# A change to a kernel

A Trainium2 kernel in raw Bass. Each change is traced through the code before it is run; then its result is given, and at the end why.

## The inputs

The reference program's inputs, by name, type and shape:

~~~text
L0_attn_x: float32 [4, 1024, 128]
L0_attn_W_in: float32 [384, 128]
L0_attn_W_out: float32 [128, 192]
L0_attn_conv_w: float32 [192, 1, 3]
L0_attn_conv_b: float32 [192]
L0_attn_dt_w: float32 [192, 192]
L0_attn_dt_b: float32 [192]
L0_attn_A: float32 [192]
L0_attn_Dp: float32 [192]
L0_ffn_gate_w: float32 [8, 128]
L0_ffn_w1: float32 [8, 128, 128]
L0_ffn_b1: float32 [8, 128]
L0_ffn_w2: float32 [8, 128, 128]
L0_ffn_b2: float32 [8, 128]
L0_ffn_w3: float32 [8, 128, 128]
L0_ffn_b3: float32 [8, 128]
L0_ffn_sw1: float32 [128, 128]
L0_ffn_sb1: float32 [128]
L0_ffn_sw2: float32 [128, 128]
L0_ffn_sb2: float32 [128]
L0_ffn_sw3: float32 [128, 128]
L0_ffn_sb3: float32 [128]
~~~

## The kernel

This version passes the check below.

~~~python
from contextlib import ExitStack
import numpy as np
import concourse.bass as bass
from concourse import mybir
ALU = mybir.AluOpType
ACT = mybir.ActivationFunctionType
F32 = mybir.dt.float32
F32R = mybir.dt.float32r
P = 128
T = 512
NCH = T // P
EPS = 1e-5
W0, W1, W2, CB, DTB, AC, DP = range(7)
def build(nc, x, xT, w_in, w_out, w_dt, chan, gate, w1, w3, w2, b1, b3, b2, sb2, out):
    tokens = x.shape[0]
    NB = tokens // T
    DI = w_out.shape[0]
    CR = DI - P
    NE = gate.shape[1]
    NX = NE + 1
    LAST = NB - 1
    rows = (P, CR)
    x_chunks = x.rearrange("(b c p) d -> b p c d", c=NCH, p=P)
    out_chunks = out.rearrange("(b c p) d -> b p c d", c=NCH, p=P)
    with ExitStack() as ctx:
        def sb(name, shape, dt=F32):
            return ctx.enter_context(nc.sbuf_tensor(name, shape, dt))
        def bank(name):
            return ctx.enter_context(nc.psum_tensor(name, [P, T], F32))
        def sem(name):
            return ctx.enter_context(nc.semaphore(name))
        win_raw = sb("win_raw", [P, 2 * DI])
        win_h, win_l = sb("win_h", [P, 2 * DI], F32R), sb("win_l", [P, 2 * DI], F32R)
        wdt_raw = sb("wdt_raw", [P, 2, 2 * P])
        wdt_h, wdt_l = sb("wdt_h", [P, 2, 2 * P], F32R), sb("wdt_l", [P, 2, 2 * P], F32R)
        wout = sb("wout", [P, 2, P])
        cv = sb("cv", [P, 2, 7])
        wgate = sb("wgate", [P, NE])
        w13_raw = sb("w13_raw", [P, 2, NX, P])
        w13_h, w13_l = sb("w13_h", [P, 2, NX, P], F32R), sb("w13_l", [P, 2, NX, P], F32R)
        w2_sb = sb("w2_sb", [P, NX, P])
        b13 = sb("b13", [P, 2, NX])
        b2_raw = sb("b2_raw", [P, P])
        b2_h, b2_l = sb("b2_h", [P, P], F32R), sb("b2_l", [P, P], F32R)
        ident = sb("ident", [P, P])
        pick_raw = sb("pick_raw", [P, NE, P])
        pick = sb("pick", [P, NE, P], F32R)
        zeros = sb("zeros", [P, T])
        group_keep = sb("group_keep", [P, NCH * NE])
        minus_half = sb("minus_half", [P, NCH])
        xw = sb("xw", [P, 2, T + 2])
        xh, xl = sb("xh", [P, 2, T + 2], F32R), sb("xl", [P, 2, T + 2], F32R)
        craw = sb("craw", [P, 2, T + 2])
        tap = sb("tap", [P, 2, T])
        conv = sb("conv", [P, 2, T])
        xconv = sb("xconv", [P, 2, 2, T])
        sz = sb("sz", [P, 2, 2, T])
        xc_h = sb("xc_h", [P, 2, 2, T], F32R)
        xc_l = sb("xc_l", [P, 2, T], F32R)
        mag = sb("mag", [P, 2, T])
        pos = sb("pos", [P, 2, T])
        dt = sb("dt", [P, 2, 2, T])
        ae = sb("ae", [P, 2, 2, T])
        x_tm = sb("x_tm", [P, 2, NCH, P])
        csum = sb("csum", [P, 2, 2, T])
        y = sb("y", [P, 2, T])
        r = sb("r", [P, NCH, P])
        stats = sb("stats", [P, NCH, 6])
        mv = sb("mv", [P, NCH, 2])
        ve = sb("ve", [P, NCH])
        rstd = sb("rstd", [P, NCH])
        x1T = sb("x1T", [P, 2, T])
        x1h, x1l = sb("x1h", [P, 2, T], F32R), sb("x1l", [P, 2, T], F32R)
        lg = sb("lg", [P, NCH, NE])
        top = sb("top", [P, NCH, 8])
        shifted = sb("shifted", [P, NCH, NE])
        ex = sb("ex", [P, NCH, NE])
        above, level, order, wanted = (sb(n, [P, NCH, NE]) for n in ("above", "level", "order", "wanted"))
        n_above = sb("n_above", [P, NCH])
        den, rden = sb("den", [P, NCH]), sb("rden", [P, NCH])
        comb = sb("comb", [P, NCH, P])
        cT = sb("cT", [P, 2, T], F32R)
        s_act = sb("s_act", [P, 2, T])
        hu = sb("hu", [P, 2, T])
        h = sb("h", [P, 3, T])
        fin = sb("fin", [P, T])
        stats2 = sb("stats2", [P, NCH, 6])
        mv2 = sb("mv2", [P, NCH, 2])
        ve2 = sb("ve2", [P, NCH])
        rstd2 = sb("rstd2", [P, NCH])
        neg_mean = sb("neg_mean", [P, NCH])
        shift2 = sb("shift2", [P, NCH])
        o_tm = sb("o_tm", [P, 2, NCH, P])
        bG, bU, bC, bY, m0, m1, m2, m3 = (bank(n) for n in ("bG", "bU", "bC", "bY", "m0", "m1", "m2", "m3"))
        ld_win, ld_small, ld_wdt, ld_wout, ld_w13, ld_w2, ld_b2 = (
            sem(n) for n in ("ld_win", "ld_small", "ld_wdt", "ld_wout", "ld_w13", "ld_w2", "ld_b2"))
        z_window, z_pool, z_dve = sem("z_window"), sem("z_pool"), sem("z_dve")
        c_ident, c_pickraw = sem("c_ident"), sem("c_pickraw")
        c_winh, c_winl, c_wdth, c_wdtl, c_w13h, c_w13l, c_pick, c_b2h, c_b2l = (
            sem(n) for n in ("c_winh", "c_winl", "c_wdth", "c_wdtl", "c_w13h", "c_w13l", "c_pick", "c_b2h", "c_b2l"))
        xw_in = [sem("xw_in0"), sem("xw_in1")]
        x_in = [sem("x_in0"), sem("x_in1")]
        o_out = [sem("o_out0"), sem("o_out1")]
        (f_xh, f_xl, f_proj, f_raw, f_cv, f_sx, f_lowA, f_lowC, f_B, f_szC, f_szA, f_dtm, f_v, f_e, f_L, f_dt,
         f_ae) = (
            sem(n) for n in ("f_xh", "f_xl", "f_proj", "f_raw", "f_cv", "f_sx", "f_lowA", "f_lowC", "f_B", "f_szC",
                             "f_szA", "f_dtm", "f_v", "f_e", "f_L", "f_dt", "f_ae"))
        (s_wd, s_g, s_cs, s_y1, s_y2, s_y, s_op, s_r, s_bn, s_mv, s_ve, s_rs, s_x1, s_xt, s_x1h, s_x1l, s_lg,
         s_l, s_d, s_ex, s_gate, s_cc, s_ct, s_cT) = (
            sem(n) for n in ("s_wd", "s_g", "s_cs", "s_y1", "s_y2", "s_y", "s_op", "s_r", "s_bn", "s_mv", "s_ve",
                             "s_rs", "s_x1", "s_xt", "s_x1h", "s_x1l", "s_lg", "s_l", "s_d", "s_ex", "s_gate",
                             "s_cc", "s_ct", "s_cT"))
        (e_g, e_u, e_cb, e_s, e_hu, e_h, e_y, e_yd, e_f, n_t, n_bn, n_mv, n_ve, n_rs, n_sh, n_o) = (
            sem(n) for n in ("e_g", "e_u", "e_cb", "e_s", "e_hu", "e_h", "e_y", "e_yd", "e_f", "n_t", "n_bn",
                             "n_mv", "n_ve", "n_rs", "n_sh", "n_o"))
        def wait(eng, s, v):
            if not (isinstance(v, int) and v <= 0):
                eng.wait_ge(s, v)
        block = ctx.enter_context(nc.Block())
        @block.sync
        def _(sp):
            sp.dma_start(win_raw[:], w_in).then_inc(ld_win, 16)
            def load_window(j):
                p = j % 2
                wait(sp, f_xl, j - 1)
                if j == 0 or j == 1:
                    sp.wait_ge(z_window, 1)
                if p == 0:
                    dst, src = xw[:, p, 1:T + 2], xT[:, j * T:(j + 1) * T + 1]
                else:
                    dst, src = xw[:, p, 0:T + 1], xT[:, j * T - 1:(j + 1) * T]
                sp.dma_start(dst, src).then_inc(xw_in[p], 16)
            load_window(0)
            sp.dma_start(cv[:, 0, :], chan[0:P, :]).then_inc(ld_small, 16)
            sp.dma_start(cv[0:CR, 1, :], chan[P:DI, :]).then_inc(ld_small, 16)
            sp.dma_start(b13[:, 0, :], b1).then_inc(ld_small, 16)
            sp.dma_start(b13[:, 1, :], b3).then_inc(ld_small, 16)
            sp.wait_ge(z_dve, 1)
            sp.dma_start(wdt_raw[:, 0, 0:DI], w_dt[0:P, :]).then_inc(ld_wdt, 16)
            sp.dma_start(wdt_raw[0:CR, 1, 0:DI], w_dt[P:DI, :]).then_inc(ld_wdt, 16)
            sp.dma_start(wdt_raw[CR:2 * CR, 1, 0:DI], w_dt[P:DI, :]).then_inc(ld_wdt, 16)
            sp.dma_start(wout[:, 0, :], w_out[0:P, :]).then_inc(ld_wout, 16)
            sp.dma_start(wout[0:CR, 1, :], w_out[P:DI, :]).then_inc(ld_wout, 16)
            sp.dma_start(wgate[:], gate).then_inc(ld_wout, 16)
            load_window(1)
            for j in range(2):
                sp.dma_start(x_tm[:, j], x_chunks[j]).then_inc(x_in[j], 16)
            sp.dma_start(w13_raw[:, 0], w1).then_inc(ld_w13, 16)
            sp.dma_start(w13_raw[:, 1], w3).then_inc(ld_w13, 16)
            sp.dma_start(w2_sb[:], w2).then_inc(ld_w2, 16)
            sp.wait_ge(z_pool, 1)
            sp.dma_start(b2_raw[0:NE, :], b2).then_inc(ld_b2, 16)
            sp.dma_start(b2_raw[NE:2 * NE, :], b2).then_inc(ld_b2, 16)
            sp.dma_start(b2_raw[2 * NE:2 * NE + 1, :], sb2).then_inc(ld_b2, 16)
            for s in range(NB + 3):
                j = s + 2
                if j < NB:
                    load_window(j)
                j = s + 1
                if 2 <= j < NB:
                    wait(sp, s_r, j - 1)
                    sp.dma_start(x_tm[:, j % 2], x_chunks[j]).then_inc(x_in[j % 2], 16)
                j = s - 3
                if j >= 0:
                    sp.wait_ge(n_o, j + 1)
                    sp.dma_start(out_chunks[j], o_tm[:, j % 2]).then_inc(o_out[j % 2], 16)
            for p in range(2):
                sp.wait_ge(o_out[p], 16 * NB // 2)
        @block.tensor
        def _(pe):
            def mm3(dst, wh, wl, mh, ml, start=True, stop=True):
                pe.matmul(dst, wh, mh, start=start, stop=False)
                pe.matmul(dst, wh, ml, start=False, stop=False)
                return pe.matmul(dst, wl, mh, start=False, stop=stop)
            def f_project(j):
                p = j % 2
                if j == 0:
                    pe.wait_ge(c_winl, 1)
                pe.wait_ge(f_xl, j + 1)
                for t, dst in ((0, m0), (1, m1)):
                    wait(pe, f_v, 2 * (j - 1) + t + 1)
                    c = slice(t * P, (t + 1) * P)
                    mm3(dst[:], win_h[:, c], win_l[:, c], xh[:, p, 1:T + 1], xl[:, p, 1:T + 1]).then_inc(f_proj, 1)
                wait(pe, f_szA, j)
                for t in range(2):
                    c = slice(t * P, (t + 1) * P)
                    last = mm3(m2[:, 2 * t:2 * t + 2], win_h[:, c], win_l[:, c],
                               xh[:, p, 0:T + 2:T + 1], xl[:, p, 0:T + 2:T + 1])
                last.then_inc(f_proj, 1)
            def f_project_z(j):
                p = j % 2
                wait(pe, s_l, j)
                pe.wait_ge(f_raw, 2 * j + 2)
                c = slice(2 * P, 3 * P)
                mm3(m2[:], win_h[:, c], win_l[:, c], xh[:, p, 1:T + 1], xl[:, p, 1:T + 1]).then_inc(f_B, 1)
            def f_dt_product(j):
                p = j % 2
                if j == 0:
                    pe.wait_ge(c_wdtl, 1)
                pe.wait_ge(f_sx, 2 * j + 2)
                pe.wait_ge(f_lowA, j + 1)
                pe.wait_ge(f_lowC, j + 1)
                pe.wait_ge(f_szC, j + 1)
                for t, dst in ((0, m0), (1, m1)):
                    c = slice(t * P, (t + 1) * P)
                    mm3(dst[:], wdt_h[:, 0, c], wdt_l[:, 0, c], xc_h[:, p, 0], xc_l[:, p], stop=False)
                    pe.matmul(dst[:], wdt_h[:, 1, c], xc_h[:, p, 1], start=False, stop=False)
                    pe.matmul(dst[:], wdt_l[:, 1, c], xc_h[:, p, 1], start=False, stop=True).then_inc(f_dtm, 1)
            def s_project(j):
                pe.wait_ge(s_y, 2 * j + 2)
                pe.wait_ge(f_raw, min(2 * (j + 2), 2 * NB))
                if j == 0:
                    pe.wait_ge(ld_wout, 48)
                for c in range(NCH):
                    k = slice(c * P, (c + 1) * P)
                    pe.matmul(m2[:, k], y[:, 0, k], wout[:, 0, :], start=True, stop=False)
                    last = pe.matmul(m2[:, k], y[:, 1, k], wout[:, 1, :], start=False, stop=True)
                last.then_inc(s_op, 1)
            def s_turn(j):
                pe.wait_ge(s_x1, j + 1)
                wait(pe, n_o, j - 1)
                for c in range(NCH):
                    k = slice(c * P, (c + 1) * P)
                    last = pe.transpose(m3[:, k], r[:, c, :], ident[:])
                last.then_inc(s_xt, 1)
            def s_route(j):
                p = j % 2
                pe.wait_ge(s_x1h, j + 1)
                pe.wait_ge(s_r, j + 1)
                for c in range(NCH):
                    last = pe.matmul(m2[:, c * NE:(c + 1) * NE], x1T[:, p, c * P:(c + 1) * P], wgate[:],
                                     start=True, stop=True)
                last.then_inc(s_lg, 1)
            def s_turn_weights(j):
                pe.wait_ge(s_cc, j + 1)
                for c in range(NCH):
                    k = slice(c * P, (c + 1) * P)
                    last = pe.transpose(m3[:, k], comb[:, c, :], ident[:])
                last.then_inc(s_ct, 1)
            def e_up(j, k):
                p = j % 2
                e = (k - 1) % NX
                if j == 0 and k == 0:
                    pe.wait_ge(c_w13l, 1)
                if k == 0:
                    pe.wait_ge(s_x1l, j + 1)
                wait(pe, e_s, NX * j + k)
                mm3(bG[:], w13_h[:, 0, e], w13_l[:, 0, e], x1h[:, p], x1l[:, p]).then_inc(e_g, 1)
                wait(pe, e_hu, NX * j + k)
                mm3(bU[:], w13_h[:, 1, e], w13_l[:, 1, e], x1h[:, p], x1l[:, p]).then_inc(e_u, 1)
            def e_spread(j, k):
                e = (k - 1) % NX
                if k == 1:
                    pe.wait_ge(s_cT, j + 1)
                    if j == 0:
                        pe.wait_ge(c_pick, 1)
                wait(pe, e_h, NE * j + k - 1)
                pe.matmul(bC[:], pick[:, e], cT[:, j % 2], start=True, stop=True).then_inc(e_cb, 1)
            def e_down(j, k):
                e = (k - 1) % NX
                if k == 0:
                    pe.wait_ge(e_hu, NX * j + 1)
                    wait(pe, e_f, j)
                    if j == 0:
                        pe.wait_ge(ld_w2, 16)
                else:
                    pe.wait_ge(e_h, NE * j + k)
                pe.matmul(bY[:], w2_sb[:, e], h[:, k % 3], start=(k == 0), stop=False).then_inc(e_y, 1)
            def e_bias(j):
                p = j % 2
                if j == 0:
                    pe.wait_ge(c_b2l, 1)
                pe.matmul(bY[:], b2_h[:], cT[:, p], start=False, stop=False)
                pe.matmul(bY[:], b2_l[:], cT[:, p], start=False, stop=True).then_inc(e_yd, 1)
            def n_turn(j):
                pe.wait_ge(e_f, j + 1)
                pe.wait_ge(s_cT, min(j + 2, NB))
                for c in range(NCH):
                    k = slice(c * P, (c + 1) * P)
                    last = pe.transpose(m3[:, k], fin[:, k], ident[:])
                last.then_inc(n_t, 1)
            pe.wait_ge(c_ident, 1)
            for s in range(NB + 3):
                F, S, E, N = s < NB, 1 <= s <= NB, 2 <= s <= NB + 1, s >= 3
                for k in range(NX):
                    if E:
                        e_up(s - 2, k)
                        if k >= 2:
                            e_down(s - 2, k - 2)
                            e_spread(s - 2, k - 1)
                    if k == 0 and N:
                        n_turn(s - 3)
                    if k == 1 and F:
                        f_project(s)
                    if k == 2 and S:
                        s_project(s - 1)
                    if k == 4 and S:
                        s_turn(s - 1)
                    if k == 4 and F:
                        f_dt_product(s)
                    if k == 5 and S:
                        s_route(s - 1)
                    if k == 6 and F:
                        f_project_z(s)
                if E:
                    e_spread(s - 2, 8)
                    e_down(s - 2, 7)
                if S:
                    s_turn_weights(s - 1)
                if E:
                    e_down(s - 2, 8)
                    e_bias(s - 2)
        @block.scalar
        def _(act):
            def split_window(j):
                p = j % 2
                act.wait_ge(xw_in[p], 16 * (j // 2 + 1))
                wait(act, f_B, j - 1)
                act.activation(xh[:, p], xw[:, p], ACT.Copy).then_inc(f_xh, 1)
            def f_taps(j):
                p = j % 2
                if j == 0:
                    act.wait_ge(ld_small, 4 * 16)
                act.wait_ge(f_proj, 3 * j + 3)
                wait(act, f_cv, 4 * j)
                for t, src in ((0, m0), (1, m1)):
                    n = rows[t]
                    act.activation(craw[0:n, t, 1:T + 1], src[0:n, :], ACT.Copy)
                    act.activation(craw[0:n, t, 0:T + 2:T + 1], m2[0:n, 2 * t:2 * t + 2], ACT.Copy)
                    act.activation(tap[0:n, t], src[0:n, :], ACT.Identity, scale=cv[0:n, t, W1:W1 + 1],
                                   bias=cv[0:n, t, CB:CB + 1]).then_inc(f_raw, 1)
                wait(act, s_y, 2 * (j - 1))
                act.activation(sz[0:CR, p, 1], m1[CR:2 * CR, :], ACT.Silu).then_inc(f_szC, 1)
            def f_silu(j):
                p = j % 2
                wait(act, f_dtm, 2 * (j - 1))
                for t in range(2):
                    n = rows[t]
                    act.wait_ge(f_cv, 4 * j + 3 + t)
                    act.activation(xconv[0:n, p, t], conv[0:n, t], ACT.Silu)
                    act.activation(xc_h[0:n, p, t], conv[0:n, t], ACT.Silu).then_inc(f_sx, 1)
            def f_silu_z(j):
                act.wait_ge(f_B, j + 1)
                act.activation(sz[:, j % 2, 0], m2[:], ACT.Silu).then_inc(f_szA, 1)
            def f_parts(j):
                for t, src in ((0, m0), (1, m1)):
                    n, bias = rows[t], cv[0:rows[t], t, DTB:DTB + 1]
                    act.wait_ge(f_dtm, 2 * j + t + 1)
                    wait(act, f_dt, 2 * (j - 1) + t + 1)
                    act.activation(mag[0:n, t], src[0:n, :], ACT.Abs, bias=bias)
                    act.activation(pos[0:n, t], src[0:n, :], ACT.Relu, bias=bias).then_inc(f_v, 1)
            def f_softplus(j):
                p = j % 2
                for t in range(2):
                    n = rows[t]
                    act.wait_ge(f_v, 2 * j + t + 1)
                    act.activation(mag[0:n, t], mag[0:n, t], ACT.Exp, scale=-1.0).then_inc(f_e, 1)
                for t in range(2):
                    n = rows[t]
                    act.wait_ge(f_e, 2 * j + t + 1)
                    act.activation(mag[0:n, t], mag[0:n, t], ACT.Ln, bias=1.0).then_inc(f_L, 1)
            def f_decay(j):
                p = j % 2
                for t in range(2):
                    n = rows[t]
                    act.wait_ge(f_dt, 2 * j + t + 1)
                    act.activation(ae[0:n, p, t], dt[0:n, p, t], ACT.Exp,
                                   scale=cv[0:n, t, AC:AC + 1]).then_inc(f_ae, 1)
            def s_exp(j):
                act.wait_ge(s_d, j + 1)
                act.activation(ex[:], shifted[:], ACT.Exp).then_inc(s_ex, 1)
            def n_norm(j):
                p = j % 2
                act.wait_ge(n_sh, j + 1)
                wait(act, o_out[p], 16 * (j // 2))
                for c in range(NCH):
                    last = act.activation(o_tm[:, p, c], m3[:, c * P:(c + 1) * P], ACT.Identity,
                                          scale=rstd2[:, c:c + 1], bias=shift2[:, c:c + 1])
                last.then_inc(n_o, 1)
            def s_copy(j):
                p = j % 2
                act.wait_ge(s_xt, j + 1)
                wait(act, e_f, j - 1)
                act.activation(x1T[:, p], m3[:], ACT.Copy)
                act.activation(x1h[:, p], m3[:], ACT.Copy).then_inc(s_x1h, 1)
            def s_copy_weights(j):
                p = j % 2
                act.wait_ge(s_ct, j + 1)
                wait(act, e_yd, j - 1)
                act.activation(cT[:, p], m3[:], ACT.Copy).then_inc(s_cT, 1)
            def e_silu(j, k):
                e = (k - 1) % NX
                act.wait_ge(e_g, NX * j + k + 1)
                wait(act, e_hu, NX * j + k - 1)
                act.activation(s_act[:, k % 2], bG[:], ACT.Silu, bias=b13[:, 0, e:e + 1]).then_inc(e_s, 1)
            act.wait_ge(ld_win, 16)
            act.activation(win_h[:], win_raw[:], ACT.Copy).then_inc(c_winh, 1)
            split_window(0)
            for s in range(NB + 3):
                F, S, E, N = s < NB, 1 <= s <= NB, 2 <= s <= NB + 1, s >= 3
                for k in range(NX):
                    if E:
                        e_silu(s - 2, k)
                    if k == 1 and F:
                        f_taps(s)
                    if k == 1 and N:
                        n_norm(s - 3)
                    if k == 2 and F:
                        f_silu(s)
                    if k == 4 and S:
                        s_copy(s - 1)
                    if k == 5 and F:
                        f_parts(s)
                    if k == 5 and (F or S):
                        act.preload_act_table_set("natural_log_exp_and_others")
                        if F:
                            f_softplus(s)
                        if S:
                            s_exp(s - 1)
                        if F:
                            f_decay(s)
                    if k == 6 and F:
                        f_silu_z(s)
                    if k == 7 and s + 1 < NB:
                        split_window(s + 1)
                    if s == 0 and k == 3:
                        act.wait_ge(ld_wdt, 48)
                        act.activation(wdt_h[:], wdt_raw[:], ACT.Copy).then_inc(c_wdth, 1)
                if S:
                    s_copy_weights(s - 1)
                if s == 0:
                    act.wait_ge(ld_w13, 32)
                    act.activation(w13_h[:].rearrange("p a e d -> p (a e d)"),
                                   w13_raw[:].rearrange("p a e d -> p (a e d)"), ACT.Copy).then_inc(c_w13h, 1)
                    act.wait_ge(c_pickraw, 2)
                    act.activation(pick[:].rearrange("p e d -> p (e d)"),
                                   pick_raw[:].rearrange("p e d -> p (e d)"), ACT.Copy).then_inc(c_pick, 1)
                    act.wait_ge(ld_b2, 48)
                    act.activation(b2_h[:], b2_raw[:], ACT.Copy).then_inc(c_b2h, 1)
        @block.vector
        def _(dve):
            gates = [0]
            def f_conv(j):
                wait(dve, f_sx, 2 * j)
                for t in range(2):
                    n = rows[t]
                    dve.wait_ge(f_raw, 2 * j + t + 1)
                    wait(dve, f_cv, 4 * j)
                    dve.scalar_tensor_tensor(out=conv[0:n, t], in0=craw[0:n, t, 0:T], scalar=cv[0:n, t, W0:W0 + 1],
                                             in1=tap[0:n, t], op0=ALU.mult, op1=ALU.add).then_inc(f_cv, 1)
                for t in range(2):
                    n = rows[t]
                    dve.wait_ge(f_cv, 4 * j + t + 1)
                    dve.scalar_tensor_tensor(out=conv[0:n, t], in0=craw[0:n, t, 2:T + 2],
                                             scalar=cv[0:n, t, W2:W2 + 1], in1=conv[0:n, t],
                                             op0=ALU.mult, op1=ALU.add).then_inc(f_cv, 1)
            def f_low(j):
                p = j % 2
                dve.wait_ge(f_sx, 2 * j + 2)
                wait(dve, f_dtm, 2 * (j - 1))
                dve.tensor_tensor(xc_h[CR:2 * CR, p, 1], xconv[0:CR, p, 1], xc_h[0:CR, p, 1].bitcast(F32),
                                  ALU.subtract).then_inc(f_lowC, 1)
            def f_soft(j):
                p = j % 2
                for t in range(2):
                    n = rows[t]
                    dve.wait_ge(f_L, 2 * j + t + 1)
                    wait(dve, s_g, 2 * (j - 2) + t + 1)
                    dve.tensor_tensor(dt[0:n, p, t], pos[0:n, t], mag[0:n, t], ALU.add).then_inc(f_dt, 1)
            def s_sum(j, t):
                p, n = j % 2, rows[t]
                dve.wait_ge(s_g, 2 * j + t + 1)
                wait(dve, s_cs, 2 * (j - 1) + t + 1)
                first = 0.0 if p == 0 else csum[0:n, 1 - p, t, T - 1:T]
                dve.tensor_tensor_scan(csum[0:n, p, t], dt[0:n, p, t], zeros[0:n], first,
                                       ALU.add, ALU.add).then_inc(s_cs, 1)
                dve.wait_ge(s_cs, 2 * j + t + 1)
                dve.tensor_tensor(ae[0:n, p, t], csum[0:n, p, t], ae[0:n, p, t], ALU.mult).then_inc(s_y1, 1)
                dve.wait_ge(s_y1, 2 * j + t + 1)
                dve.scalar_tensor_tensor(out=ae[0:n, p, t], in0=xconv[0:n, p, t], scalar=cv[0:n, t, DP:DP + 1],
                                         in1=ae[0:n, p, t], op0=ALU.mult, op1=ALU.add).then_inc(s_y2, 1)
            def s_stats(j):
                p = j % 2
                dve.wait_ge(s_op, j + 1)
                dve.wait_ge(x_in[p], 16 * (j // 2 + 1))
                wait(dve, s_xt, j)
                flat = r[:].rearrange("p c d -> p (c d)")
                dve.tensor_tensor(flat, m2[:], x_tm[:, p].rearrange("p c d -> p (c d)"), ALU.add).then_inc(s_r, 1)
                dve.wait_ge(s_r, j + 1)
                for c in range(NCH):
                    last = dve.bn_stats(stats[:, c], r[:, c])
                last.then_inc(s_bn, 1)
                dve.wait_ge(s_bn, j + 1)
                for c in range(NCH):
                    last = dve.bn_aggr(mv[:, c], stats[:, c])
                last.then_inc(s_mv, 1)
            def s_norm(j):
                dve.wait_ge(s_rs, j + 1)
                for c in range(NCH):
                    last = dve.tensor_scalar(r[:, c], r[:, c], mv[:, c, 0:1], rstd[:, c:c + 1],
                                             ALU.subtract, ALU.mult)
                last.then_inc(s_x1, 1)
            flat = lambda t: t[:].rearrange("p c e -> p (c e)")
            def step(ins):
                gates[0] += 1
                ins.then_inc(s_gate, 1)
                dve.wait_ge(s_gate, gates[0])
            def s_gating(j):
                dve.wait_ge(s_lg, j + 1)
                dve.tensor_copy(flat(lg), m2[:, 0:NCH * NE]).then_inc(s_l, 1)
                dve.wait_ge(s_l, j + 1)
                for c in range(NCH):
                    last = dve.max(top[:, c], lg[:, c])
                step(last)
                best = top[:, :, 0:1].broadcast_to([P, NCH, NE])
                second = top[:, :, 1:2].broadcast_to([P, NCH, NE])
                dve.tensor_tensor(shifted[:], lg[:], best, ALU.subtract).then_inc(s_d, 1)
                dve.tensor_tensor(above[:], lg[:], second, ALU.is_gt)
                dve.tensor_tensor(n_above[:], top[:, :, 0], top[:, :, 1], ALU.is_gt)
                step(dve.tensor_tensor(level[:], lg[:], second, ALU.is_equal))
                step(dve.tensor_tensor_scan(flat(order), group_keep[:], flat(level), 0.0, ALU.mult, ALU.add))
                step(dve.tensor_tensor(order[:], order[:], n_above[:].unsqueeze(2).broadcast_to([P, NCH, NE]), ALU.add))
                step(dve.scalar_tensor_tensor(out=flat(wanted), in0=flat(order), scalar=2.0, in1=flat(level),
                                              op0=ALU.is_le, op1=ALU.mult))
                step(dve.tensor_tensor(wanted[:], wanted[:], above[:], ALU.add))
            def s_gating_end(j):
                dve.wait_ge(s_ex, j + 1)
                dve.tensor_tensor(wanted[:], wanted[:], ex[:], ALU.mult)
                step(dve.tensor_reduce(den[:], ex[:], mybir.AxisListType.X, ALU.add))
                step(dve.reciprocal(rden[:], den[:]))
                step(dve.tensor_tensor(wanted[:], wanted[:], rden[:].unsqueeze(2).broadcast_to([P, NCH, NE]), ALU.mult))
                wait(dve, s_ct, j)
                step(dve.tensor_copy(comb[:, :, 0:NE].bitcast(F32R), wanted[:]))
                dve.tensor_tensor(comb[:, :, NE:2 * NE].bitcast(F32R), wanted[:], comb[:, :, 0:NE],
                                  ALU.subtract).then_inc(s_cc, 1)
            def e_gate(j, k):
                e = (k - 1) % NX
                dve.wait_ge(e_s, NX * j + k + 1)
                dve.wait_ge(e_u, NX * j + k + 1)
                if k == 0:
                    wait(dve, e_y, NX * j - 2)
                else:
                    wait(dve, e_h, NE * j + k - 2)
                dve.scalar_tensor_tensor(out=h[:, 0] if k == 0 else hu[:, k % 2], in0=bU[:],
                                         scalar=b13[:, 1, e:e + 1], in1=s_act[:, k % 2],
                                         op0=ALU.add, op1=ALU.mult).then_inc(e_hu, 1)
            def e_weigh(j, k):
                dve.wait_ge(e_hu, NX * j + k + 1)
                dve.wait_ge(e_cb, NE * j + k)
                wait(dve, e_y, NX * j + k - 2)
                dve.tensor_tensor(h[:, k % 3], hu[:, k % 2], bC[:], ALU.mult).then_inc(e_h, 1)
            def e_sum(j):
                dve.wait_ge(e_yd, j + 1)
                wait(dve, n_t, j)
                dve.tensor_tensor(fin[:], bY[:], x1T[:, j % 2], ALU.add).then_inc(e_f, 1)
            def n_stats(j):
                dve.wait_ge(n_t, j + 1)
                for c in range(NCH):
                    last = dve.bn_stats(stats2[:, c], m3[:, c * P:(c + 1) * P])
                last.then_inc(n_bn, 1)
                dve.wait_ge(n_bn, j + 1)
                for c in range(NCH):
                    last = dve.bn_aggr(mv2[:, c], stats2[:, c])
                last.then_inc(n_mv, 1)
            dve.memset(wdt_raw[:], 0.0)
            dve.memset(wout[:], 0.0).then_inc(z_dve, 1)
            dve.memset(y[CR:P, 1], 0.0)
            dve.memset(zeros[:], 0.0)
            dve.memset(comb[:], 0.0)
            dve.memset(group_keep[:], 1.0).then_inc(z_dve, 1)
            dve.wait_ge(z_dve, 2)
            dve.memset(group_keep[:, 0:NCH * NE:NE], 0.0)
            dve.memset(comb[:, :, 2 * NE:2 * NE + 1], 1.0).then_inc(z_dve, 1)
            dve.wait_ge(c_winh, 1)
            dve.tensor_tensor(win_l[:], win_raw[:], win_h[:].bitcast(F32), ALU.subtract).then_inc(c_winl, 1)
            dve.wait_ge(ld_small, 4 * 16)
            dve.wait_ge(z_dve, 3)
            for s in range(NB + 3):
                F, S, E, N = s < NB, 1 <= s <= NB, 2 <= s <= NB + 1, s >= 3
                if N:
                    e_sum(s - 3)
                for k in range(NX):
                    if E:
                        e_gate(s - 2, k)
                        if k >= 2:
                            e_weigh(s - 2, k - 1)
                    if k == 0 and S:
                        s_sum(s - 1, 0)
                    if k == 0 and N:
                        n_stats(s - 3)
                    if k == 1 and S:
                        s_sum(s - 1, 1)
                    if k == 1 and F:
                        f_conv(s)
                    if k == 2 and F:
                        f_low(s)
                    if k == 3 and S:
                        s_stats(s - 1)
                        s_norm(s - 1)
                    if k == 5 and S:
                        s_gating(s - 1)
                    if k == 5 and F:
                        f_soft(s)
                    if k == 6 and S:
                        s_gating_end(s - 1)
                    if s == 0 and k == 3:
                        dve.wait_ge(c_wdth, 1)
                        dve.tensor_tensor(wdt_l[:], wdt_raw[:], wdt_h[:].bitcast(F32), ALU.subtract).then_inc(c_wdtl, 1)
                if E:
                    e_weigh(s - 2, NE)
        @block.gpsimd
        def _(pool):
            def split_low(j):
                p = j % 2
                pool.wait_ge(f_xh, j + 1)
                wait(pool, f_B, j - 1)
                pool.tensor_tensor(xl[:, p], xw[:, p], xh[:, p].bitcast(F32), ALU.subtract).then_inc(f_xl, 1)
            def f_low(j):
                p = j % 2
                pool.wait_ge(f_sx, 2 * j + 1)
                wait(pool, f_dtm, 2 * j)
                pool.tensor_tensor(xc_l[:, p], xconv[:, p, 0], xc_h[:, p, 0].bitcast(F32),
                                   ALU.subtract).then_inc(f_lowA, 1)
            def s_weigh(j, t):
                p, n = j % 2, rows[t]
                pool.wait_ge(f_ae, 2 * j + t + 1)
                pool.tensor_tensor(dt[0:n, p, t], dt[0:n, p, t], xconv[0:n, p, t], ALU.mult).then_inc(s_wd, 1)
                pool.wait_ge(s_wd, 2 * j + t + 1)
                pool.tensor_tensor(dt[0:n, p, t], dt[0:n, p, t], ae[0:n, p, t], ALU.mult).then_inc(s_g, 1)
            def s_z(j, t):
                p, n = j % 2, rows[t]
                pool.wait_ge(s_y2, 2 * j + t + 1)
                wait(pool, s_op, j)
                if j == 0:
                    pool.wait_ge(z_dve, 2)
                pool.tensor_tensor(y[0:n, t], ae[0:n, p, t], sz[0:n, p, t], ALU.mult).then_inc(s_y, 1)
            def inv_std(j, have, mean_var, shifted_var, eps_done, count, result, done):
                pool.wait_ge(have, j + 1)
                pool.tensor_scalar(shifted_var[:], mean_var[:, :, 1], EPS, 1.0, ALU.add, ALU.mult).then_inc(eps_done, 1)
                pool.wait_ge(eps_done, count)
                pool.tensor_tensor(result[:], shifted_var[:], minus_half[:], ALU.pow).then_inc(done, 1)
            def n_shift(j):
                pool.tensor_scalar(neg_mean[:], mv2[:, :, 0], -1.0, 1.0, ALU.mult, ALU.mult).then_inc(n_ve, 1)
                pool.wait_ge(n_ve, 2 * j + 2)
                pool.wait_ge(n_rs, j + 1)
                pool.tensor_tensor(shift2[:], neg_mean[:], rstd2[:], ALU.mult).then_inc(n_sh, 1)
            def s_low(j):
                p = j % 2
                pool.wait_ge(s_x1h, j + 1)
                wait(pool, e_yd, j - 1)
                pool.tensor_tensor(x1l[:, p], x1T[:, p], x1h[:, p].bitcast(F32), ALU.subtract).then_inc(s_x1l, 1)
            pool.memset(xw[:, :, 0:T + 2:T + 1], 0.0).then_inc(z_window, 1)
            pool.memset(ident[:], 0.0)
            pool.memset(pick_raw[:], 0.0)
            pool.memset(b2_raw[:], 0.0)
            pool.memset(minus_half[:], -0.5).then_inc(z_pool, 1)
            pool.wait_ge(z_pool, 1)
            pool.affine_select(out=ident[:], in_=ident[:], compare_op=ALU.not_equal, fill=1.0, base=0,
                               pattern=[[-1, P]], channel_multiplier=1).then_inc(c_ident, 1)
            pool.affine_select(out=pick_raw[:], in_=pick_raw[:], compare_op=ALU.not_equal, fill=1.0, base=0,
                               pattern=[[-1, NE], [0, P]], channel_multiplier=1).then_inc(c_pickraw, 1)
            pool.wait_ge(c_pickraw, 1)
            pool.affine_select(out=pick_raw[:], in_=pick_raw[:], compare_op=ALU.not_equal, fill=1.0, base=-NE,
                               pattern=[[-1, NE], [0, P]], channel_multiplier=1).then_inc(c_pickraw, 1)
            split_low(0)
            for s in range(NB + 3):
                F, S, E, N = s < NB, 1 <= s <= NB, 2 <= s <= NB + 1, s >= 3
                if S:
                    s_z(s - 1, 0)
                if N:
                    inv_std(s - 3, n_mv, mv2, ve2, n_ve, 2 * (s - 3) + 1, rstd2, n_rs)
                    n_shift(s - 3)
                if S:
                    s_z(s - 1, 1)
                if F:
                    f_low(s)
                if S:
                    inv_std(s - 1, s_mv, mv, ve, s_ve, s, rstd, s_rs)
                    s_low(s - 1)
                if s + 1 < NB:
                    split_low(s + 1)
                if F:
                    s_weigh(s, 0)
                    s_weigh(s, 1)
                if s == 0:
                    pool.wait_ge(c_w13h, 1)
                    pool.tensor_tensor(w13_l[:].rearrange("p a e d -> p (a e d)"),
                                       w13_raw[:].rearrange("p a e d -> p (a e d)"),
                                       w13_h[:].bitcast(F32).rearrange("p a e d -> p (a e d)"),
                                       ALU.subtract).then_inc(c_w13l, 1)
                    pool.wait_ge(c_b2h, 1)
                    pool.tensor_tensor(b2_l[:], b2_raw[:], b2_h[:].bitcast(F32), ALU.subtract).then_inc(c_b2l, 1)
def kernel(**inputs):
    import concourse.bacc as bacc
    from concourse.bass_utils import run_bass_kernel_spmd
    i = {k.replace("L0_", ""): np.asarray(v) for k, v in inputs.items()}
    B, L, D = i["attn_x"].shape
    DI = i["attn_W_out"].shape[1]
    x = i["attn_x"].reshape(B * L, D)
    w_in = i["attn_W_in"]
    w_in = np.concatenate([w_in[:P], w_in[P:DI], w_in[DI + P:], w_in[DI:DI + P]])
    stack = lambda routed, shared: np.concatenate([i[routed], i[shared][None]]).swapaxes(0, 1)
    arrays = {
        "x": x,
        "xT": x.T,
        "w_in": w_in.T,
        "w_out": i["attn_W_out"].T,
        "w_dt": i["attn_dt_w"].T,
        "chan": np.stack([*i["attn_conv_w"][:, 0].T, i["attn_conv_b"], i["attn_dt_b"], i["attn_A"], i["attn_Dp"]], 1),
        "gate": i["ffn_gate_w"].T,
        "w1": stack("ffn_w1", "ffn_sw1"),
        "w3": stack("ffn_w3", "ffn_sw3"),
        "w2": stack("ffn_w2", "ffn_sw2"),
        "b1": stack("ffn_b1", "ffn_sb1"),
        "b3": stack("ffn_b3", "ffn_sb3"),
        "b2": i["ffn_b2"],
        "sb2": i["ffn_sb2"][None],
    }
    arrays = {f"{k}_dram": np.ascontiguousarray(v) for k, v in arrays.items()}
    nc = bacc.Bacc("TRN2", target_bir_lowering=False, num_devices=1)
    args = [nc.dram_tensor(k, a.shape, mybir.dt.from_np(a.dtype), kind="ExternalInput").ap()
            for k, a in arrays.items()]
    out = nc.dram_tensor("out_dram", (B * L, D), F32, kind="ExternalOutput").ap()
    build(nc, *args, out)
    got = run_bass_kernel_spmd(nc, [arrays], core_ids=[0]).results[0]["out_dram"]
    return got.reshape(B, L, D)
~~~

## The check

Each version is built for the chip and then run in the instruction-level simulator with its race detector on. The run must end, and the outputs must be finite and agree with the reference within bounds. A version can fail by a data race, a semaphore race, a deadlock, NaN or inf, wrong values, a read of memory that it has not written, or a refusal by the build. The simulator fills memory that was never written with NaN and refuses most reads of bytes that still belong to an earlier tile.

## Change 1, to the kernel above

~~~diff
--- before.py
+++ after.py
@@ -152,7 +152,7 @@
             sp.dma_start(b2_raw[0:NE, :], b2).then_inc(ld_b2, 16)
             sp.dma_start(b2_raw[NE:2 * NE, :], b2).then_inc(ld_b2, 16)
             sp.dma_start(b2_raw[2 * NE:2 * NE + 1, :], sb2).then_inc(ld_b2, 16)
-            for s in range(NB + 3):
+            for s in range(NB + 4):
                 j = s + 2
                 if j < NB:
                     load_window(j)
@@ -160,7 +160,7 @@
                 if 2 <= j < NB:
                     wait(sp, s_r, j - 1)
                     sp.dma_start(x_tm[:, j % 2], x_chunks[j]).then_inc(x_in[j % 2], 16)
-                j = s - 3
+                j = s - 4
                 if j >= 0:
                     sp.wait_ge(n_o, j + 1)
                     sp.dma_start(out_chunks[j], o_tm[:, j % 2]).then_inc(o_out[j % 2], 16)
@@ -179,6 +179,8 @@
                 pe.wait_ge(f_xl, j + 1)
                 for t, dst in ((0, m0), (1, m1)):
                     wait(pe, f_v, 2 * (j - 1) + t + 1)
+                    if t == 1:
+                        wait(pe, s_r, j - 1)
                     c = slice(t * P, (t + 1) * P)
                     mm3(dst[:], win_h[:, c], win_l[:, c], xh[:, p, 1:T + 1], xl[:, p, 1:T + 1]).then_inc(f_proj, 1)
                 wait(pe, f_szA, j)
@@ -189,7 +191,7 @@
                 last.then_inc(f_proj, 1)
             def f_project_z(j):
                 p = j % 2
-                wait(pe, s_l, j)
+                wait(pe, s_l, j - 1)
                 pe.wait_ge(f_raw, 2 * j + 2)
                 c = slice(2 * P, 3 * P)
                 mm3(m2[:], win_h[:, c], win_l[:, c], xh[:, p, 1:T + 1], xl[:, p, 1:T + 1]).then_inc(f_B, 1)
@@ -208,17 +210,17 @@
                     pe.matmul(dst[:], wdt_l[:, 1, c], xc_h[:, p, 1], start=False, stop=True).then_inc(f_dtm, 1)
             def s_project(j):
                 pe.wait_ge(s_y, 2 * j + 2)
-                pe.wait_ge(f_raw, min(2 * (j + 2), 2 * NB))
+                pe.wait_ge(f_v, min(2 * (j + 2), 2 * NB))
                 if j == 0:
                     pe.wait_ge(ld_wout, 48)
                 for c in range(NCH):
                     k = slice(c * P, (c + 1) * P)
-                    pe.matmul(m2[:, k], y[:, 0, k], wout[:, 0, :], start=True, stop=False)
-                    last = pe.matmul(m2[:, k], y[:, 1, k], wout[:, 1, :], start=False, stop=True)
+                    pe.matmul(m1[:, k], y[:, 0, k], wout[:, 0, :], start=True, stop=False)
+                    last = pe.matmul(m1[:, k], y[:, 1, k], wout[:, 1, :], start=False, stop=True)
                 last.then_inc(s_op, 1)
             def s_turn(j):
                 pe.wait_ge(s_x1, j + 1)
-                wait(pe, n_o, j - 1)
+                wait(pe, s_cT, j)
                 for c in range(NCH):
                     k = slice(c * P, (c + 1) * P)
                     last = pe.transpose(m3[:, k], r[:, c, :], ident[:])
@@ -226,13 +228,14 @@
             def s_route(j):
                 p = j % 2
                 pe.wait_ge(s_x1h, j + 1)
-                pe.wait_ge(s_r, j + 1)
+                pe.wait_ge(f_raw, min(2 * (j + 3), 2 * NB))
                 for c in range(NCH):
                     last = pe.matmul(m2[:, c * NE:(c + 1) * NE], x1T[:, p, c * P:(c + 1) * P], wgate[:],
                                      start=True, stop=True)
                 last.then_inc(s_lg, 1)
             def s_turn_weights(j):
                 pe.wait_ge(s_cc, j + 1)
+                wait(pe, n_o, j - 1)
                 for c in range(NCH):
                     k = slice(c * P, (c + 1) * P)
                     last = pe.transpose(m3[:, k], comb[:, c, :], ident[:])
@@ -274,42 +277,41 @@
                 pe.matmul(bY[:], b2_l[:], cT[:, p], start=False, stop=True).then_inc(e_yd, 1)
             def n_turn(j):
                 pe.wait_ge(e_f, j + 1)
-                pe.wait_ge(s_cT, min(j + 2, NB))
+                pe.wait_ge(s_x1h, min(j + 3, NB))
                 for c in range(NCH):
                     k = slice(c * P, (c + 1) * P)
                     last = pe.transpose(m3[:, k], fin[:, k], ident[:])
                 last.then_inc(n_t, 1)
             pe.wait_ge(c_ident, 1)
-            for s in range(NB + 3):
-                F, S, E, N = s < NB, 1 <= s <= NB, 2 <= s <= NB + 1, s >= 3
+            for s in range(NB + 4):
+                F, S, R, E, N = s < NB, 1 <= s <= NB, 2 <= s <= NB + 1, 3 <= s <= NB + 2, s >= 4
                 for k in range(NX):
                     if E:
-                        e_up(s - 2, k)
+                        e_up(s - 3, k)
                         if k >= 2:
-                            e_down(s - 2, k - 2)
-                            e_spread(s - 2, k - 1)
-                    if k == 0 and N:
-                        n_turn(s - 3)
+                            e_down(s - 3, k - 2)
+                            e_spread(s - 3, k - 1)
+                    if k == 1 and R:
+                        s_turn(s - 2)
                     if k == 1 and F:
                         f_project(s)
-                    if k == 2 and S:
+                    if k == 3 and R:
+                        s_route(s - 2)
+                    if k == 3 and N:
+                        n_turn(s - 4)
+                    if k == 5 and F:
+                        f_project_z(s)
+                        f_dt_product(s)
+                    if k == 6 and S:
                         s_project(s - 1)
-                    if k == 4 and S:
-                        s_turn(s - 1)
-                    if k == 4 and F:
-                        f_dt_product(s)
-                    if k == 5 and S:
-                        s_route(s - 1)
-                    if k == 6 and F:
-                        f_project_z(s)
                 if E:
-                    e_spread(s - 2, 8)
-                    e_down(s - 2, 7)
-                if S:
-                    s_turn_weights(s - 1)
+                    e_spread(s - 3, NE)
+                    e_down(s - 3, NX - 2)
+                if R:
+                    s_turn_weights(s - 2)
                 if E:
-                    e_down(s - 2, 8)
-                    e_bias(s - 2)
+                    e_down(s - 3, NX - 1)
+                    e_bias(s - 3)
         @block.scalar
         def _(act):
             def split_window(j):
@@ -366,7 +368,7 @@
                     act.wait_ge(f_dt, 2 * j + t + 1)
                     act.activation(ae[0:n, p, t], dt[0:n, p, t], ACT.Exp,
                                    scale=cv[0:n, t, AC:AC + 1]).then_inc(f_ae, 1)
-            def s_exp(j):
+            def r_exp(j):
                 act.wait_ge(s_d, j + 1)
                 act.activation(ex[:], shifted[:], ACT.Exp).then_inc(s_ex, 1)
             def n_norm(j):
@@ -396,38 +398,38 @@
             act.wait_ge(ld_win, 16)
             act.activation(win_h[:], win_raw[:], ACT.Copy).then_inc(c_winh, 1)
             split_window(0)
-            for s in range(NB + 3):
-                F, S, E, N = s < NB, 1 <= s <= NB, 2 <= s <= NB + 1, s >= 3
+            for s in range(NB + 4):
+                F, S, R, E, N = s < NB, 1 <= s <= NB, 2 <= s <= NB + 1, 3 <= s <= NB + 2, s >= 4
                 for k in range(NX):
                     if E:
-                        e_silu(s - 2, k)
+                        e_silu(s - 3, k)
+                    if k == 0 and E:
+                        s_copy_weights(s - 3)
                     if k == 1 and F:
                         f_taps(s)
-                    if k == 1 and N:
-                        n_norm(s - 3)
-                    if k == 2 and F:
+                    if k == 2 and R:
+                        s_copy(s - 2)
+                    if k == 3 and F:
                         f_silu(s)
-                    if k == 4 and S:
-                        s_copy(s - 1)
+                    if k == 3 and s == 0:
+                        act.wait_ge(ld_wdt, 48)
+                        act.activation(wdt_h[:], wdt_raw[:], ACT.Copy).then_inc(c_wdth, 1)
                     if k == 5 and F:
                         f_parts(s)
-                    if k == 5 and (F or S):
+                    if k == 5 and (F or R):
                         act.preload_act_table_set("natural_log_exp_and_others")
                         if F:
                             f_softplus(s)
-                        if S:
-                            s_exp(s - 1)
+                        if R:
+                            r_exp(s - 2)
                         if F:
                             f_decay(s)
                     if k == 6 and F:
                         f_silu_z(s)
-                    if k == 7 and s + 1 < NB:
+                    if k == 7 and N:
+                        n_norm(s - 4)
+                    if k == 8 and s + 1 < NB:
                         split_window(s + 1)
-                    if s == 0 and k == 3:
-                        act.wait_ge(ld_wdt, 48)
-                        act.activation(wdt_h[:], wdt_raw[:], ACT.Copy).then_inc(c_wdth, 1)
-                if S:
-                    s_copy_weights(s - 1)
                 if s == 0:
                     act.wait_ge(ld_w13, 32)
                     act.activation(w13_h[:].rearrange("p a e d -> p (a e d)"),
@@ -485,7 +487,7 @@
                 dve.wait_ge(x_in[p], 16 * (j // 2 + 1))
                 wait(dve, s_xt, j)
                 flat = r[:].rearrange("p c d -> p (c d)")
-                dve.tensor_tensor(flat, m2[:], x_tm[:, p].rearrange("p c d -> p (c d)"), ALU.add).then_inc(s_r, 1)
+                dve.tensor_tensor(flat, m1[:], x_tm[:, p].rearrange("p c d -> p (c d)"), ALU.add).then_inc(s_r, 1)
                 dve.wait_ge(s_r, j + 1)
                 for c in range(NCH):
                     last = dve.bn_stats(stats[:, c], r[:, c])
@@ -575,39 +577,40 @@
             dve.tensor_tensor(win_l[:], win_raw[:], win_h[:].bitcast(F32), ALU.subtract).then_inc(c_winl, 1)
             dve.wait_ge(ld_small, 4 * 16)
             dve.wait_ge(z_dve, 3)
-            for s in range(NB + 3):
-                F, S, E, N = s < NB, 1 <= s <= NB, 2 <= s <= NB + 1, s >= 3
+            for s in range(NB + 4):
+                F, S, R, E, N = s < NB, 1 <= s <= NB, 2 <= s <= NB + 1, 3 <= s <= NB + 2, s >= 4
                 if N:
-                    e_sum(s - 3)
+                    e_sum(s - 4)
                 for k in range(NX):
                     if E:
-                        e_gate(s - 2, k)
+                        e_gate(s - 3, k)
                         if k >= 2:
-                            e_weigh(s - 2, k - 1)
-                    if k == 0 and S:
+                            e_weigh(s - 3, k - 1)
+                    if k == 1 and S:
                         s_sum(s - 1, 0)
-                    if k == 0 and N:
-                        n_stats(s - 3)
-                    if k == 1 and S:
+                    if k == 2 and F:
+                        f_conv(s)
+                    if k == 3 and S:
                         s_sum(s - 1, 1)
-                    if k == 1 and F:
-                        f_conv(s)
-                    if k == 2 and F:
+                    if k == 4 and F:
                         f_low(s)
-                    if k == 3 and S:
-                        s_stats(s - 1)
-                        s_norm(s - 1)
-                    if k == 5 and S:
-                        s_gating(s - 1)
-                    if k == 5 and F:
-                        f_soft(s)
-                    if k == 6 and S:
-                        s_gating_end(s - 1)
-                    if s == 0 and k == 3:
+                    if k == 4 and s == 0:
                         dve.wait_ge(c_wdth, 1)
                         dve.tensor_tensor(wdt_l[:], wdt_raw[:], wdt_h[:].bitcast(F32), ALU.subtract).then_inc(c_wdtl, 1)
+                    if k == 4 and R:
+                        s_gating(s - 2)
+                    if k == 5 and N:
+                        n_stats(s - 4)
+                    if k == 6 and F:
+                        f_soft(s)
+                    if k == 7 and S:
+                        s_stats(s - 1)
+                    if k == 7 and R:
+                        s_gating_end(s - 2)
+                    if k == 8 and S:
+                        s_norm(s - 1)
                 if E:
-                    e_weigh(s - 2, NE)
+                    e_weigh(s - 3, NE)
         @block.gpsimd
         def _(pool):
             def split_low(j):
@@ -663,25 +666,27 @@
             pool.affine_select(out=pick_raw[:], in_=pick_raw[:], compare_op=ALU.not_equal, fill=1.0, base=-NE,
                                pattern=[[-1, NE], [0, P]], channel_multiplier=1).then_inc(c_pickraw, 1)
             split_low(0)
-            for s in range(NB + 3):
-                F, S, E, N = s < NB, 1 <= s <= NB, 2 <= s <= NB + 1, s >= 3
+            for s in range(NB + 4):
+                F, S, R, E, N = s < NB, 1 <= s <= NB, 2 <= s <= NB + 1, 3 <= s <= NB + 2, s >= 4
                 if S:
                     s_z(s - 1, 0)
-                if N:
-                    inv_std(s - 3, n_mv, mv2, ve2, n_ve, 2 * (s - 3) + 1, rstd2, n_rs)
-                    n_shift(s - 3)
-                if S:
-                    s_z(s - 1, 1)
+                if R:
+                    s_low(s - 2)
                 if F:
                     f_low(s)
                 if S:
+                    s_z(s - 1, 1)
+                if N:
+                    inv_std(s - 4, n_mv, mv2, ve2, n_ve, 2 * (s - 4) + 1, rstd2, n_rs)
+                    n_shift(s - 4)
+                if F:
+                    s_weigh(s, 0)
+                if S:
                     inv_std(s - 1, s_mv, mv, ve, s_ve, s, rstd, s_rs)
-                    s_low(s - 1)
+                if F:
+                    s_weigh(s, 1)
                 if s + 1 < NB:
                     split_low(s + 1)
-                if F:
-                    s_weigh(s, 0)
-                    s_weigh(s, 1)
                 if s == 0:
                     pool.wait_ge(c_w13h, 1)
                     pool.tensor_tensor(w13_l[:].rearrange("p a e d -> p (a e d)"),
~~~

### Trace

1. The hunks, in order.
   - SP: the loop runs to `NB + 4` and stores use `j = s - 4`.
   - PE `f_project`: a `s_r` wait is added before m1.
   - `f_project_z`: the `s_l` wait is loosened to `j - 1`.
   - `s_project`: it moves from m2 to m1, and its `f_raw` wait becomes `f_v`.
   - `s_turn`: `n_o` becomes `s_cT, j`.
   - `s_route`: `s_r` becomes `f_raw`.
   - `s_turn_weights`: it gains `n_o, j - 1`.
   - `n_turn`: `s_cT` becomes `s_x1h`.
   - PE schedule: a stage R (s-2) is added, E is s-3, N is s-4, and blocks move between values of k.
   - ACT: `s_exp` is renamed `r_exp`; `s_copy`, `f_silu`, `n_norm`, `split_window` and `s_copy_weights` move.
   - DVE: `s_stats` reads m1; `f_soft` moves from k 5 to k 6; others move.
   - Pool: the order changes.

2. Is m1 safe? In stage s, PE issues `f_project(s)`, `f_dt_product(s)`, `s_project(s-1)`. With j = s-1, `s_project` waits `f_v, min(2 * (j + 2), 2 * NB)` = 2s+2, so `f_parts(s)` has read both banks. The next `f_project(s+1)` waits `s_r` at s, which is `s_stats(s-1)`. At s = NB there is no `f_project`, but `s_turn(NB-2)` stands earlier on PE and waits `s_x1` at NB-1, which follows `s_stats(NB-2)` on DVE. m1 is ordered.

3. Is m2 safe? `s_route(s-2)` waits `f_raw` at 2(s+1), past the taps' read of the edge columns. `f_project_z(s)` waits `s_l` at s-1, which is the gating copy of block s-2. The next edge write waits `f_szA`. At s = NB, `s_route` has no direct wait for `f_silu_z(NB-1)`, but `s_x1h` at NB-1 comes from `s_copy(NB-2)`, issued later on ACT. The Trainium skill's PSUM page calls the ScalarE queue strict FIFO, so that read precedes it.

4. Is m3 safe? `s_turn(s-2)` waits `s_cT` at s-2, so `s_copy_weights(s-3)` is done. `n_turn(s-4)` waits `s_x1h` at s-1, so `s_copy(s-2)` is done. `s_turn_weights(s-2)` waits `n_o` at s-3, so `n_norm(s-4)` is done. In stage NB+2, `n_turn(NB-2)` follows `e_spread(NB-1, 1)`, which waits `s_cT` at NB. In stage NB+3, `e_f` at NB depends on `e_silu(NB-1, 8)`, placed on ACT after `n_norm(NB-2)` at k 7. The bank holds up.

5. Do SBUF reuses survive the extra stage? `s_copy(j)` waits `e_f, j - 1`, freeing x1T[p] from block j-2. `s_copy_weights(j)` waits `e_yd, j - 1`, freeing cT[p]. `s_stats(j)` waits `s_xt, j`, freeing `r`. `f_taps(j)` waits `s_y` at 2(j-1), which frees `sz`, `xconv` and `ae` of block j-2. `comb` is covered by `wait(dve, s_ct, j)`.

6. Next come the moves inside the k loop, where one engine's later instruction may be needed by its own earlier one. ACT at k = 5, with F and E true, runs in this order: `e_silu(s-3, 5)`, `f_parts(s)`, `f_softplus(s)`, `r_exp(s-2)`, `f_decay(s)`. Only afterwards, at k = 6, comes `e_silu(s-3, 6)`.
   `f_decay(s)` begins with `act.wait_ge(f_dt, 2 * j + t + 1)`. The only increment of `f_dt` is in DVE's `f_soft`.

7. Where is `f_soft(s)` now? Under `if k == 6 and F:`. DVE's k = 6 trip starts with `if E: e_gate(s - 3, k)`. That call starts with `dve.wait_ge(e_s, NX * j + k + 1)`, here `NX*(s-3) + 7`.
   The only increments of `e_s` are in `e_silu`, one per k. By the end of ACT's k = 5 `e_silu` the count is `NX*(s-3) + 6`. The seventh comes from `e_silu(s-3, 6)`, behind `f_decay(s)` on ACT.

8. Can an earlier increment of `f_dt` let `f_decay` through? For s = 3, `f_decay(3)` needs `f_dt` at 7. `f_soft(0)`, `f_soft(1)` and `f_soft(2)` give 6. The seventh needs `f_soft(3)`. Could a spare `e_s` let `e_gate` through? At j = 0, k = 6 it needs 7, while `e_silu(0, 0..5)` gives 6. Both counts are exactly one short.

9. So at s = 3 ACT waits at k 5 for `f_dt >= 7`, and DVE waits at k 6 in `e_gate(0, 6)` for `e_s >= 7`. Each holds the other's producer behind it. Neither wait depends on timing.
   The old schedule had no such cycle: `f_soft` stood at k = 5, after `e_gate` for k = 5, whose `e_silu` preceded `f_decay`.

10. Does the cycle need a particular NB? It needs a stage with `s < NB` and `3 <= s`, so NB of at least 4. In stages 0 to 2, E is false and `f_soft` passes. NB must be even for the final `16 * NB // 2` waits, so only NB = 2 would escape. The five-deep pipeline points to more blocks.

11. Remaining cross-waits: `r_exp(s-2)` at ACT k 5 needs `s_d` from `s_gating` at DVE k 4, which needs nothing later from ACT. Pool's `inv_std(s-1)` waits on `s_stats` at DVE k 7, before `s_norm` at k 8, after `s_weigh(s, 0)`. `n_norm` at ACT k 7 is fed by `n_stats` at DVE k 5. These close no cycle.

12. Weighing: banks and buffers are ordered on every path followed. The one fault is certain on every schedule once NB reaches 4: `f_decay` on ACT and `e_gate(·, 6)` on DVE wait on each other in stage 3, before any store is issued. The forecast is a deadlock.

Verdict before the run: it deadlocks (chance of passing: 4 in 100).

### Result

The version deadlocked.

~~~text
DeadlockException: Deadlock detected!
simulate(): machine quiescent with 48 timeline(s) still parked — deadlock:
  core 0 I-1762: parked on SemWait { wait: SyncWait { sync_type: semaphore, id: 142, ant_name: Some("f_dt"), wait_mode: sem_ge_imm, wait_value: Some(7), wait_reg: None }, receive_overhead_ns: 8 }
  core 0 I-2490: parked on SemWait { wait: SyncWait { sync_type: semaphore, id: 171, ant_name: Some("e_s"), wait_mode: sem_ge_imm, wait_value: Some(7), wait_reg: None }, receive_overhead_ns: 11 }
  core 0 I-3673: parked on SemWait { wait: SyncWait { sync_type: semaphore, id: 143, ant_name: Some("f_ae"), wait_mode: sem_ge_imm, wait_value: Some(7), wait_reg: None }, receive_overhead_ns: 35 }
[cut]
~~~

## Trying a fix

Steps 6 to 9 found this fault. The message parks I-1762 on `f_dt` at 7 (`f_decay(3)`), I-2490 on `e_s` at 7 (`e_gate(0, 6)`), and I-3673 on `f_ae` at 7, Pool's dependent `s_weigh(3, 0)`. The rest is cut. The repair must place `f_soft` before DVE's `e_gate` for k 6.

~~~diff
--- before.py
+++ after.py
@@ -602,5 +602,5 @@
                     if k == 5 and N:
                         n_stats(s - 4)
-                    if k == 6 and F:
+                    if k == 5 and F:
                         f_soft(s)
                     if k == 7 and S:
~~~

At k 5, `f_soft(s)` waits only for `f_L` and an older `s_g`; `f_L` rests on ACT's k 5 work, PE's k 5 product and DVE's k 4 `f_low`, all ahead of it. `n_stats` before it needs PE's k 3 `n_turn`. No count or bank changes. The remaining risk is a later race or cycle that the stage 3 deadlock hid; none appears in the bank and buffer waits followed to the drain, so a pass is likely. Chance of passing: 91 in 100.

The patched version passed the check.

The run confirms that the patched version ends, with no race reported and values within bounds; it was not run on a chip. The patch cures the fault by removing the wait cycle. It gives up one part of the change, the move of `f_soft` to k = 6. "The repair must place `f_soft` before DVE's `e_gate` for k 6" is too strong: `f_decay(s)` could instead follow ScalarE's k = 6 `e_silu`. No run tested that place.

## Why change 1 failed

The rule comes from the code: an increment behind a wait on its own engine cannot feed what that wait depends on. In the first kernel `f_soft` stood at k = 5, ahead of the next trip's `e_gate`, and that protected both waits. A chip would hang too (not run), since each engine runs its own instruction stream and meets the others only through semaphores.

The trace in hindsight. The forecast was right, and by the real cause. Steps 7 and 8 decided it, and both hold: the message prints both waits for 7, and the counts of 6 follow from the code.

Step 10 inferred that the block count reaches 4; the parked wait of `f_decay(3)` settles it. Steps 2 to 5 and 11 closed the bank, buffer and cross-wait doubts; the patched version passed with the race detector on, which agrees with them in the simulator. No second fault showed.

To carry over. When a software-pipelined loop is re-timed by moving calls between values of k, check each moved increment and each moved wait: no wait that stands ahead of an increment on its engine may need, directly or through other engines, an increment that is issued only after the wait being fed. Run the first stage in which both calls are active with real semaphore counts.
